# A change to a kernel

A Trainium2 kernel in raw Bass. Each change is traced through the code before it is run; then its result is given, and at the end why.

## The inputs

From the reference program:

~~~python
kernel_name = 'mk_gps_d1_gnn_r8_5c8d10'
~~~

The reference program's inputs, by name, type and shape:

~~~text
x: float32 [1250, 512]
src: int32 [40000]
dst: int32 [40000]
edge_weight1: float32 [40000, 1]
L0_gnn_eps: float32 [4]
L0_gnn_We: float32 [4, 1, 512]
L0_gnn_be: float32 [4, 512]
L0_gnn_W1: float32 [4, 512, 512]
L0_gnn_b1: float32 [4, 512]
L0_gnn_gamma: float32 [4, 512]
L0_gnn_beta: float32 [4, 512]
L0_gnn_W2: float32 [4, 512, 512]
L0_gnn_b2: float32 [4, 512]
L0_mix_Wq: float32 [512, 512]
L0_mix_bq: float32 [512]
L0_mix_Wk: float32 [512, 512]
L0_mix_bk: float32 [512]
L0_mix_Wv: float32 [512, 512]
L0_mix_bv: float32 [512]
L0_mix_Wp: float32 [512, 512]
L0_mix_bp: float32 [512]
L0_ffn_Ws: float32 [512, 8]
L0_ffn_bs: float32 [8]
L0_ffn_W1: float32 [8, 512, 256]
L0_ffn_b1: float32 [8, 256]
L0_ffn_W2: float32 [8, 256, 512]
L0_ffn_b2: float32 [8, 512]
~~~

## The kernel

This version passes the check below. Parts that the changes do not touch are left out, as marked.

~~~python
import concourse.bass as bass
from concourse import mybir
from contextlib import ExitStack
def build_gps_block(nc, io, out):
    f32, i32 = mybir.dt.float32, mybir.dt.int32
    ALU, ACT, AX = mybir.AluOpType, mybir.ActivationFunctionType, mybir.AxisListType
    P = 128
    N, D = io["x"].shape
    E = io["src"].shape[0]
    L = io["L0_gnn_W1"].shape[0]
    NE, _, F = io["L0_ffn_W1"].shape
    HD = D // 8
    EPS = 1e-5
    KD = D // P
    KF = F // P
    NT = -(-N // P)
    LAST = N - (NT - 1) * P
    CUT = [(0, 512), (512, 512), (1024, N - 1024)]
    TILES_OF_CUT = [range(0, 4), range(4, 8), range(8, NT)]
    U = 4
    CE = U * P
    NC = -(-E // CE)
    FULL = E // CE
    TAIL = E - FULL * CE
    assert NC == FULL + 1 and 0 < TAIL <= P and FULL % 3 == 0
    ITER = FULL // 3
    WIN = 32
    NW = -(-N // WIN)
    AW = N + WIN + 2
    FAR = 4000.0
    BIG = 8000.0
    SPANS = [(2 * j, 2) for j in range(NT)] + [(2 * NT + j, 1) for j in range(ITER - 2 * NT)]
    PIECES = len(SPANS)
    OUT_TILES = [range(j * NT // (PIECES - NT), (j + 1) * NT // (PIECES - NT)) for j in range(PIECES - NT)]
    def rows(t):
        return LAST if t == NT - 1 else P
    with ExitStack() as ctx:
        def sb(name, shape, dt=f32):
            return ctx.enter_context(nc.sbuf_tensor(name, shape, dt))
        def sem(name):
            return ctx.enter_context(nc.semaphore(name))
        table = nc.dram_tensor("x_table", [N, D], f32).ap()
        ring = sb("ring", [P, 6 * U * D])
        gathered = ring[:, 0:3 * U * D].rearrange("p (k u d) -> p k u d", k=3, u=U)
        message = ring[:, 3 * U * D:].rearrange("p (k u d) -> p k u d", k=3, u=U)
        xrow = ring[:, 0:NT * D].rearrange("p (t d) -> p t d", t=NT)
        xplus = ring[:, NT * D:2 * NT * D].rearrange("p (t d) -> p t d", t=NT)
        ew1 = ring[:, 0:NE * KD * F].rearrange("p (e k f) -> p e k f", e=NE, k=KD)
        onehot = sb("onehot", [P, (FULL * U + 1) * WIN])
        oh = onehot[:, :].rearrange("p (t j) -> p t j", j=WIN)
        ew2 = onehot[:, 0:NE * KF * D].rearrange("p (e k f) -> p e k f", e=NE, k=KF)
        aggT = sb("aggT", [P, KD, AW])
        hT = [aggT[:, 2 * b:2 * b + 2, 0:N] for b in range(2)]
        xT = sb("xT", [P, KD, N])
# ... lines 55 to 63 left out
        wv = w2
        mix = sb("mix", [P, NT, D])
        edge_rows = mix[0:NC, 0:7, :]
        relT = mix[:, 8, 0:NC * U].rearrange("p (c u) -> p c u", u=U)
        we_bc = sb("we_bc", [P, D])
        b2rows = we_bc[0:NE, :]
        be_bc = sb("be_bc", [P, D])
# ... lines 71 to 73 left out
        xtile = stage[:, 1, :]
        kvblk = sb("kvblk", [P, D])
        ksblk = sb("ksblk", [P, D])
        qkbias = sb("qkbias", [1, 2 * D])
        idxT = sb("idxT", [P, NC + 2, U], i32)
        wT = sb("wT", [P, NC, U])
        remT = sb("remT", [P, NC, U])
        idx_slot = sb("idx_slot", [P, 3, U], i32)
        base_i = sb("base_i", [1, NC], i32)
        left_f = sb("left_f", [1, NC + 1])
        left_i = sb("left_i", [1, 1], i32)
        ident = sb("ident", [P, P])
        iota_i = sb("iota_i", [P, WIN], i32)
        iota = sb("iota", [P, WIN])
        ones = sb("ones", [P, P])
# ... lines 89 to 106 left out
        ps = [ctx.enter_context(nc.psum_tensor(f"ps{i}", [P, 512], f32)) for i in range(8)]
        ident_ready = sem("ident_ready")
        iota_made = sem("iota_made")
# ... lines 110 to 113 left out
        mixw_loaded = sem("mixw_loaded")
# ... lines 115 to 138 left out
        idx_ready = sem("idx_ready")
        gather_go = sem("gather_go")
        got = [sem(f"got{k}") for k in range(3)]
        summed = sem("summed")
        relu_done = sem("relu_done")
        window_done = sem("window_done")
        flushed = sem("flushed")
        slow_idx = sem("slow_idx")
        slow_got = sem("slow_got")
# ... lines 148 to 154 left out
        qkv_done = sem("qkv_done")
# ... lines 156 to 188 left out
        NPAR = L * KD
        @block.sync
        def _(sp):
# ... lines 192 to 203 left out
            sp.dma_start(params_row[4 * NPAR:, :], io["L0_ffn_b1"].rearrange("e (c p) -> (e c) p", p=P)).then_inc(small_loaded, 16)
            sp.dma_start(eps_bc[:, :], io["L0_gnn_eps"].rearrange("(a l) -> a l", a=1).to_broadcast([P, L])).then_inc(small_loaded, 16)
            sp.dma_start(be_bc[:, :], io["L0_gnn_be"][0:1, :].to_broadcast([P, D])).then_inc(be_loaded, 16)
            sp.dma_start(we_bc[:, :], io["L0_gnn_We"][0, :, :].to_broadcast([P, D])).then_inc(we_loaded, 16)
            sp.dma_start(wq, io["L0_mix_Wq"].rearrange("(k p) n -> p k n", p=P)).then_inc(mixw_loaded, 16)
            sp.dma_start(wk, io["L0_mix_Wk"].rearrange("(k p) n -> p k n", p=P)).then_inc(mixw_loaded, 16)
            sp.dma_start(wv[:, :, :], io["L0_mix_Wv"].rearrange("(k p) n -> p k n", p=P)).then_inc(mixw_loaded, 16)
            sp.dma_start(qkbias[:, 0:D], io["L0_mix_bq"].rearrange("(a n) -> a n", a=1)).then_inc(mixw_loaded, 16)
            sp.dma_start(qkbias[:, D:], io["L0_mix_bk"].rearrange("(a n) -> a n", a=1)).then_inc(mixw_loaded, 16)
            sp.dma_start(bv_bc, io["L0_mix_bv"].rearrange("(a n) -> a n", a=1).to_broadcast([P, D])).then_inc(mixw_loaded, 16)
            for t in range(NT):
                sp.wait_ge(xp_ready, t + 1)
                sp.dma_start(table[t * P:t * P + rows(t), :], xplus[0:rows(t), t, :]).then_inc(table_stored[t % 2], 16)
            sp.dma_start(bp_bc[:, :], io["L0_mix_bp"].rearrange("(a n) -> a n", a=1).to_broadcast([P, D])).then_inc(bp_loaded, 16)
            sp.wait_ge(qkv_done, 3 * NT)
            sp.dma_start(wp, io["L0_mix_Wp"].rearrange("(k p) n -> p k n", p=P)).then_inc(wp_loaded, 16)
            sp.dma_start(w2[:, :, :], io["L0_gnn_W2"][0].rearrange("(k p) n -> p k n", p=P)).then_inc(w2_loaded, 16)
# ... lines 221 to 250 left out
        def _(gp):
            gp.memset(xrow[:, NT - 1, :], 0.0).then_inc(pads_ready, 1)
            gp.memset(edge_rows[:, 0, :], 0.0).then_inc(pads_ready, 1)
            gp.memset(edge_rows[:, 1, :].bitcast(i32), int(FAR)).then_inc(pads_ready, 1)
            gp.memset(edge_rows[:, 2, :], 0.0).then_inc(pads_ready, 1)
            gp.memset(ident[:, :], 0.0).then_inc(iota_made, 1)
            gp.memset(ones[:, :], 1.0).then_inc(iota_made, 1)
            gp.iota(iota_i[:, :], [[1, WIN]], base=0, channel_multiplier=0).then_inc(iota_made, 1)
            gp.wait_ge(iota_made, 3)
            gp.affine_select(out=ident[:, :], in_=ident[:, :], compare_op=ALU.not_equal, fill=1.0, base=0,
                             pattern=[[-1, P]], channel_multiplier=1).then_inc(ident_ready, 1)
            def gather(k, u, done):
                gp.indirect_dma_start(out=gathered[:, k, u, :], out_offset=None, in_=table[:, :],
                                      in_offset=bass.IndirectOffsetOnAxis(ap=idx_slot[:, k, u:u + 1], axis=0)
                                      ).then_inc(done, 16)
            def messages(l):
                for b in range(2):
                    gp.wait_ge(table_stored[b], (l + 1) * (NT // 2) * 16)
                gp.wait_ge(idx_ready, l * NC + 3)
                gp.sem_inc(gather_go)
                with gp.Fori(0, ITER) as i:
                    for k in range(3):
                        gp.wait_ge(idx_ready, l * NC + i * 3 + k + 1)
                        gp.sem_inc(gather_go)
                        for u in range(U):
                            gather(k, u, got[k])
                gp.wait_ge(idx_ready, l * NC + FULL + 1)
                gp.sem_inc(gather_go)
                gather(0, 0, got[0])
                left = gp.value_load(left_i[0:1, 0:1], min_val=0, max_val=1)
                with gp.If(left > 0):
                    with gp.Fori(0, NC) as c:
                        gp.wait_ge(slow_idx, l * NC + c + 1)
                        gp.sem_inc(gather_go)
                        for u in range(U):
                            gather(0, u, slow_got)
# ... lines 287 to 293 left out
        def _(v):
            n = [0]
            def step(ins):
                ins.then_inc(dve, 1)
                n[0] += 1
                v.wait_ge(dve, n[0])
            def root_of_var(mvv, cnt, s):
                step(v.tensor_scalar(sc[:, 0, 0:cnt], mvv, EPS, None, ALU.add))
                v.sem_inc(root_in)
                v.wait_ge(act_root, s)
                step(v.reciprocal(sc[:, 2, 0:cnt], sc[:, 1, 0:cnt]))
                step(v.tensor_tensor(sc[:, 4, 0:cnt], sc[:, 0, 0:cnt], sc[:, 2, 0:cnt], ALU.mult))
                step(v.tensor_tensor(sc[:, 5, 0:cnt], sc[:, 4, 0:cnt], sc[:, 2, 0:cnt], ALU.mult))
                step(v.tensor_scalar(sc[:, 6, 0:cnt], sc[:, 5, 0:cnt], -0.5, 1.5, ALU.mult, ALU.add))
                step(v.tensor_tensor(sc[:, 3, 0:cnt], sc[:, 2, 0:cnt], sc[:, 6, 0:cnt], ALU.mult))
# ... lines 309 to 314 left out
            for t in range(NT):
                ins = v.tensor_scalar(xrow[:, t, :], xrow[:, t, :], mv[:, t, 0:1], sc[:, 3, t:t + 1], ALU.subtract, ALU.mult)
                ins.then_inc(ln_ready, 1)
                v.wait_ge(ln_ready, t + 1)
                v.tensor_tensor(xplus[:, t, :], xrow[:, t, :], be_bc[:, :], ALU.add).then_inc(xp_ready, 1)
            v.wait_ge(edges_loaded, 96)
            step(v.tensor_copy(edge_rows[:, 3, :], edge_rows[:, 0, :].bitcast(i32)))
            step(v.tensor_copy(edge_rows[:, 4, :], edge_rows[:, 1, :].bitcast(i32)))
            step(v.tensor_reduce(edge_sc[:, 0:1], edge_rows[:, 4, :], AX.X, ALU.min))
            step(v.tensor_scalar(edge_rows[:, 5, :], edge_rows[:, 4, :], edge_sc[:, 0:1], None, ALU.subtract))
            step(v.tensor_scalar(edge_rows[:, 6, :], edge_rows[:, 5, :], 16.0, BIG, ALU.is_lt, ALU.mult))
            step(v.tensor_tensor(edge_rows[:, 6, :], edge_rows[:, 6, :], edge_rows[:, 4, :], ALU.add))
            step(v.tensor_reduce(edge_sc[:, 1:2], edge_rows[:, 6, :], AX.X, ALU.min))
            v.sem_inc(edges_ready)
            v.wait_ge(iota_made, 3)
            step(v.tensor_copy(iota[:, :], iota_i[:, :]))
            def chunked(m):
                return ps[m][:, 0:U * NC].rearrange("p (u c) -> p c u", u=U)
            v.wait_ge(edgeT, 4)
            step(v.tensor_copy(idxT[:, 0:NC, :], chunked(0)))
            step(v.tensor_copy(idxT[:, NC:NC + 2, :], idxT[:, 1:3, :]))
            v.sem_inc(idxT_ready)
            step(v.tensor_copy(wT[:, :, :], chunked(1)))
            step(v.tensor_copy(relT, chunked(2)))
            step(v.tensor_copy(remT[:, :, :], chunked(3)))
            v.wait_ge(edgeT, 5)
            step(v.tensor_copy(base_i[:, :], ps[4][0:1, 0:NC]))
            step(v.tensor_copy(left_f[:, 0:NC], ps[4][0:1, P:P + NC]))
            step(v.tensor_reduce(left_f[:, NC:NC + 1], left_f[:, 0:NC], AX.X, ALU.min))
            step(v.tensor_scalar(left_i[:, :], left_f[:, NC:NC + 1], FAR, None, ALU.is_lt))
            step(v.tensor_copy(params[:, :], ps[5][:, 0:4 * NPAR + NE * KF]))
            nt1 = FULL * U + 1
            rel = mix[:, 8, 0:nt1].unsqueeze(2).to_broadcast([P, nt1, WIN])
            step(v.tensor_tensor(oh, iota[:, :].unsqueeze(1).to_broadcast([P, nt1, WIN]), rel, ALU.is_equal))
            step(v.memset(oh[:, :, 16:32], 0.0))
            v.wait_ge(small_loaded, 96)
            step(v.tensor_scalar(eps1[:, :], eps_bc[:, :], 1.0, None, ALU.add))
            step(v.memset(aggT[:, :, N:AW], 0.0))
# ... lines 353 to 358 left out
            v.sem_inc(slow_add)
            v.sem_inc(prep_done)
            prep_steps = n[0]
            def add_edges(l, k, c, uses, first, tiles=U):
                v.wait_ge(got[k], uses)
                for u in range(tiles):
                    ins = v.scalar_tensor_tensor(out=gathered[:, k, u, :], in0=we_bc[:, :], scalar=wT[:, bass.ds(c, 1), u:u + 1].rearrange("p a b -> p (a b)"),
                                                 in1=gathered[:, k, u, :], op0=ALU.mult, op1=ALU.add)
                ins.then_inc(summed, 1)
            def flush(l, k, c):
                base = v.value_load(base_i[0:1, bass.ds(c, 1)], min_val=0, max_val=N - 1)
                v.wait_ge(window_done, l * NC + c + 4)
                v.wait_ge(flushed, l * (NC + 1) + 3 + c)
                at = aggT[:, :, bass.ds(base, WIN)]
                v.tensor_tensor(at, ps[k][:, 0:KD * WIN].rearrange("p (a b) -> p a b", a=KD), at, ALU.add).then_inc(flushed, 1)
            GOT0 = ITER * U * 16 + 16
            GOT = ITER * U * 16
            def piece(l, lo, count):
                with v.Fori(lo, lo + count) as i:
                    for k in range(3):
                        c = i * 3 + k
                        add_edges(l, k, c, l * (GOT0 if k == 0 else GOT) + i * (U * 16) + U * 16, 0)
                        flush(l, (k + 1) % 3, c - 2)
            def messages(l, beside):
                v.wait_ge(we_loaded, l * 16 + 16)
                add_edges(l, 0, 0, l * GOT0 + U * 16, 0)
                add_edges(l, 1, 1, l * GOT + U * 16, 0)
                add_edges(l, 2, 2, l * GOT + U * 16, 0)
                flush(l, 0, 0)
                if beside:
                    for j, (lo, count) in enumerate(SPANS):
                        if j >= NT:
                            beside(j)
                        first = 1 if j == 0 else 0
                        piece(l, lo + first, count - first)
                        if j < NT:
                            beside(j)
                else:
                    piece(l, 1, ITER - 1)
                add_edges(l, 0, FULL, (l + 1) * GOT0, 0, tiles=1)
                for c in range(FULL - 2, NC):
                    flush(l, c % 3, c)
            def general(l):
                left = v.value_load(left_i[0:1, 0:1], min_val=0, max_val=1)
                with v.If(left > 0):
                    with v.Fori(0, NC) as c:
                        v.wait_ge(slow_got, (l * NC + c + 1) * U * 16)
                        for u in range(U):
                            ins = v.scalar_tensor_tensor(out=gathered[:, 0, u, :], in0=we_bc[:, :], scalar=wT[:, bass.ds(c, 1), u:u + 1].rearrange("p a b -> p (a b)"),
                                                         in1=gathered[:, 0, u, :], op0=ALU.mult, op1=ALU.add)
                        ins.then_inc(slow_sum, 1)
                        v.wait_ge(slow_add, (l * NC + c) * (2 * NW + 1) + 1)
                        v.tensor_copy(f_rem[:, :], remT[:, bass.ds(c, 1), :].rearrange("p a u -> p (a u)")).then_inc(slow_add, 1)
                        with v.Fori(0, NW) as w:
                            done = (l * NC + c) * (2 * NW + 1) + w * 2
                            v.wait_ge(slow_add, done + 2)
                            v.tensor_tensor(f_oh[:, :, :], iota[:, :].unsqueeze(1).to_broadcast([P, U, WIN]),
                                            f_rem[:, :].unsqueeze(2).to_broadcast([P, U, WIN]), ALU.is_equal).then_inc(slow_oh, 1)
                            v.wait_ge(slow_oh, (l * NC + c) * NW + w + 1)
                            v.tensor_scalar(f_rem[:, :], f_rem[:, :], float(WIN), None, ALU.subtract).then_inc(slow_add, 1)
                            v.wait_ge(slow_win, (l * NC + c) * NW + w + 1)
                            at = aggT[:, :, bass.ds(w * WIN, WIN)]
                            v.tensor_tensor(at, ps[0][:, 0:KD * WIN].rearrange("p (a b) -> p a b", a=KD), at, ALU.add).then_inc(slow_add, 1)
            def batch_norm(l, base):
                n0 = [0]
                def bstep(ins):
                    ins.then_inc(dve, 1)
                    n0[0] += 1
                    v.wait_ge(dve, base + n0[0])
# ... lines 428 to 446 left out
            def attention(j):
                if j < NT:
                    r = rows(j)
                    for m, (bank, shape, dst) in enumerate(((3, None, None), (4, None, None))):
                        v.wait_ge(qkv_done, 3 * j + m + 1)
                        pr = P if m == 0 else r
                        src = ps[bank][0:pr, :]
                        if m == 0 and r < P:
                            src = src.rearrange("p (c n) -> p c n", n=P)[:, :, 0:r]
                        tmp = mixtmp[0:pr, 0, :]
                        o = mix[0:pr, j, :] if m == 0 else mixtmp[0:pr, 1, :]
                        if m == 0 and r < P:
                            tmp = tmp.rearrange("p (c n) -> p c n", n=P)[:, :, 0:r]
                            o = o.rearrange("p (c n) -> p c n", n=P)[:, :, 0:r]
                        if m == 1 and j > 0:
                            v.wait_ge(kv_done, j)
                        v.tensor_scalar(tmp, src, 0.0, None, ALU.min).then_inc(mix_t, 1)
                        v.wait_ge(mix_exp, 2 * j + m + 1)
                        step(v.scalar_tensor_tensor(out=o, in0=src, scalar=0.0, in1=tmp, op0=ALU.max, op1=ALU.add))
                    v.wait_ge(qkv_done, 3 * j + 3)
                    step(v.tensor_tensor(mixtmp[0:r, 2, :], ps[5][0:r, :], bv_bc[0:r, :], ALU.add))
                    v.sem_inc(mix_kv_in)
                    v.wait_ge(kv_done, j + 1)
                    kvp = ps[6][:, :].rearrange("p (a e) -> p a e", e=P)
                    if j == 0:
                        step(v.tensor_copy(kvacc, kvp))
                        step(v.tensor_copy(ksum[:, :], ps[7][:, 0:KD]))
                    else:
                        step(v.tensor_tensor(kvacc, kvp, kvacc, ALU.add))
                        step(v.tensor_tensor(ksum[:, :], ps[7][:, 0:KD], ksum[:, :], ALU.add))
                    v.sem_inc(kv_taken)
                    if j == NT - 1:
                        step(v.memset(kvblk[:, :], 0.0))
                        step(v.memset(ksblk[:, :], 0.0))
                        for h in range(2):
                            q = slice(h * HD, (h + 1) * HD)
                            step(v.tensor_copy(kvblk[q, :].rearrange("p (a e) -> p a e", e=P)[:, :, q], kvacc[q, :, q]))
                            for a in range(KD):
                                step(v.tensor_scalar(ksblk[q, a * P + h * HD:a * P + (h + 1) * HD], ones[q, 0:HD], ksum[q, a:a + 1], None, ALU.mult))
                        v.sem_inc(kvblk_ready)
                else:
                    for t in OUT_TILES[j - NT]:
                        r = rows(t)
                        num, den = ps[3], ps[4]
                        cols = lambda ap: ap.rearrange("p (c n) -> p c n", n=P)[:, :, 0:r]
                        v.wait_ge(nd_done, t + 1)
                        step(v.reciprocal(cols(mixtmp[:, 3, :]), cols(den[:, :])))
                        step(v.tensor_tensor(cols(mix[:, t, :]), cols(num[:, :]), cols(mixtmp[:, 3, :]), ALU.mult))
                        v.sem_inc(att_ready)
                        v.wait_ge(proj_done, t + 1)
                        if t == 0:
                            v.wait_ge(bp_loaded, 16)
                        step(v.tensor_tensor(mix[0:r, t, :], ps[5][0:r, :], bp_bc[0:r, :], ALU.add))
                        v.wait_ge(xtile_loaded, 16 * (t + 1))
                        step(v.tensor_tensor(mix[0:r, t, :], mix[0:r, t, :], xtile[0:r, :], ALU.add))
                        v.sem_inc(mix_done)
            def stage_rows(l):
                v.wait_ge(be_loaded, l * 16 + 16)
                for t in range(NT):
                    r = rows(t)
                    v.wait_ge(rowT, (l - 1) * NT + t + 1)
                    v.wait_ge(table_stored[t % 2], (l * (NT // 2) + t // 2) * 16)
                    v.tensor_tensor(stage[0:r, t % 2, :], ps[t % 2][0:r, :], be_bc[0:r, :], ALU.add).then_inc(staged, 1)
                for k in range(KD):
                    ins = v.tensor_scalar(aggT[:, k, 0:N], xT[:, k, :], eps1[:, bass.ds(l, 1)], None, ALU.mult)
                    ins.then_inc(flushed, 1) if k == KD - 1 else None
# ... lines 513 to 577 left out
        def _(a):
            def root(s, src, dst):
                a.wait_ge(root_in, s)
                a.activation(dst, src, ACT.Sqrt).then_inc(act_root, 1)
            root(1, sc[:, 0, :], sc[:, 1, :])
            for t in range(NT):
                r = rows(t)
                a.wait_ge(prepT, t + 1)
                a.activation(xT[:, :, t * P:t * P + r], ps[6 + t % 2][:, :].rearrange("p (c n) -> p c n", n=P)[:, :, 0:r], ACT.Copy).then_inc(xnT_ready, 1)
            a.wait_ge(idxT_ready, 1)
            for k in range(3):
                a.activation(idx_slot[:, k, :], idxT[:, k, :], ACT.Copy).then_inc(idx_ready, 1)
            def relu(l, k, c, tiles=U):
                a.wait_ge(summed, l * NC + c + 1)
                a.wait_ge(window_done, l * NC + c + 1)
                a.activation(message[:, k, 0:tiles, :], gathered[:, k, 0:tiles, :], ACT.Relu).then_inc(relu_done, 1)
            def piece(l, lo, count):
                with a.Fori(lo, lo + count) as i:
                    for k in range(3):
                        relu(l, k, i * 3 + k)
                        a.wait_ge(relu_done, l * NC + i * 3 + k + 1)
                        a.activation(idx_slot[:, k, :], idxT[:, bass.ds(i * 3 + k + 3, 1), :].rearrange("p a u -> p (a u)"), ACT.Copy).then_inc(idx_ready, 1)
            def last_chunk(l):
                relu(l, 0, FULL, tiles=1)
                a.wait_ge(relu_done, l * NC + NC)
                a.activation(idx_slot[:, 0, :], idxT[:, 0, :], ACT.Copy).then_inc(idx_ready, 1)
            def general(l):
                left = a.value_load(left_i[0:1, 0:1], min_val=0, max_val=1)
                with a.If(left > 0):
                    with a.Fori(0, NC) as c:
                        a.wait_ge(idx_ready, l * NC + NC + 3)
                        a.activation(idx_slot[:, 0, :], idxT[:, bass.ds(c, 1), :].rearrange("p a u -> p (a u)"), ACT.Copy).then_inc(slow_idx, 1)
                        a.wait_ge(slow_sum, l * NC + c + 1)
                        a.activation(message[:, 0, :, :], gathered[:, 0, :, :], ACT.Relu).then_inc(slow_relu, 1)
                        a.wait_ge(slow_win, (l * NC + c + 1) * NW)
                    a.activation(idx_slot[:, 0, :], idxT[:, 0, :], ACT.Copy)
            def dense(l):
                for fo in range(KD):
                    root(l * 4 + fo + 2, sc[:, 0, 0:1], sc[:, 1, 0:1])
                    a.wait_ge(shift_ready, l * 4 + fo + 1)
                    for s, (lo, w) in enumerate(CUT):
                        a.activation(zT[:, fo, lo:lo + w], ps[2 + 3 * (fo % 2) + s][:, 0:w], ACT.Relu,
                                     bias=sc[:, 4, fo:fo + 1], scale=sc[:, 3, fo:fo + 1]).then_inc(z_ready, 1)
                for s, (lo, w) in enumerate(CUT):
                    for fo in range(KD):
                        g = s * KD + fo
                        a.wait_ge(mm2_done, l * 12 + g + 1)
                        a.activation(xT[:, fo, lo:lo + w], ps[2 + g % 6][:, 0:w], ACT.Relu, bias=cur[:, 3, fo:fo + 1]).then_inc(x_ready, 1)
            for j, (lo, count) in enumerate(SPANS):
                piece(0, lo, count)
                if j < NT:
                    r = rows(j)
                    for m in range(2):
# ... lines 631 to 633 left out
                            tmp = tmp.rearrange("p (c n) -> p c n", n=P)[:, :, 0:r]
                        a.wait_ge(mix_t, 2 * j + m + 1)
                        a.activation(tmp, tmp, ACT.Exp).then_inc(mix_exp, 1)
            last_chunk(0)
            general(0)
            dense(0)
            with a.Fori(1, L) as l:
                piece(l, 0, ITER)
                last_chunk(l)
                general(l)
                dense(l)
            root(L * 4 + 2, sc[:, 0, :], sc[:, 1, :])
# ... lines 646 to 660 left out
        def _(pe):
            def mm(o, lhsT, rhs, start, stop):
                return nc.tensor.matmul(o, lhsT, rhs, start=start, stop=stop)
            for _ in range(3):
                pe.sem_inc(window_done)
            pe.wait_ge(ident_ready, 1)
            for t in range(NT):
                r = rows(t)
# ... lines 669 to 682 left out
            npar = 4 * NPAR + NE * KF
            pe.transpose(ps[5][:, 0:npar], params_row[:, :], ident[0:npar, 0:npar]).then_inc(edgeT, 1)
            pe.wait_ge(prep_done, 1)
            def windows(l, k, c, tiles=U):
                pe.wait_ge(relu_done, l * NC + c + 1)
                pe.wait_ge(flushed, l * (NC + 1) + c + 1)
                for q in range(KD):
                    for u in range(tiles):
                        ins = mm(ps[k][:, q * WIN:(q + 1) * WIN], message[:, k, u, q * P:(q + 1) * P],
                                 oh[:, bass.ds(c * U + u, 1), :].rearrange("p a j -> p (a j)"), u == 0, u == tiles - 1)
                ins.then_inc(window_done, 1)
            def piece(l, lo, count):
                with pe.Fori(lo, lo + count) as i:
                    for k in range(3):
                        windows(l, k, i * 3 + k)
            def general(l):
                left = pe.value_load(left_i[0:1, 0:1], min_val=0, max_val=1)
                with pe.If(left > 0):
                    with pe.Fori(0, NC) as c:
                        pe.wait_ge(slow_relu, l * NC + c + 1)
                        pe.sem_inc(slow_go)
                        with pe.Fori(0, NW) as w:
                            pe.wait_ge(slow_oh, (l * NC + c) * NW + w + 1)
                            for q in range(KD):
                                for u in range(U):
                                    ins = mm(ps[0][:, q * WIN:(q + 1) * WIN], message[:, 0, u, q * P:(q + 1) * P], f_oh[:, u, :], u == 0, u == U - 1)
                            ins.then_inc(slow_win, 1)
                    pe.wait_ge(slow_add, (l + 1) * NC * (2 * NW + 1) + 1)
            def attention(j):
                if j < NT:
                    r = rows(j)
                    cols = slice(j * P, j * P + r)
                    if j == 0:
                        pe.wait_ge(mixw_loaded, 96)
                    if j > 0:
                        pe.wait_ge(mix_kv_in, j)
                    for c in range(KD):
                        for k in range(KD):
                            mm(ps[3][:, c * P:c * P + r], wq[:, k, c * P:(c + 1) * P], xT[:, k, cols], k == 0, False)
                        ins = mm(ps[3][:, c * P:c * P + r], qkbias[:, c * P:(c + 1) * P], ones[0:1, 0:r], False, True)
                    ins.then_inc(qkv_done, 1)
                    for k in range(KD):
                        mm(ps[4][0:r, :], xT[:, k, cols], wk[:, k, :], k == 0, False)
                    mm(ps[4][0:r, :], ones[0:1, 0:r], qkbias[:, D:], False, True).then_inc(qkv_done, 1)
                    for k in range(KD):
                        ins = mm(ps[5][0:r, :], xT[:, k, cols], wv[:, k, :], k == 0, k == KD - 1)
                    ins.then_inc(qkv_done, 1)
                else:
                    if j == NT:
                        pe.wait_ge(kvblk_ready, 1)
                        pe.wait_ge(wp_loaded, 16)
                    for t in OUT_TILES[j - NT]:
                        r = rows(t)
                        if t > 0:
                            pe.wait_ge(mix_done, t)
                        for bank, blk in ((3, kvblk), (4, ksblk)):
                            for c in range(KD):
                                ins = mm(ps[bank][:, c * P:c * P + r], blk[:, c * P:(c + 1) * P], mix[:, t, c * P:c * P + r], True, True)
                        ins.then_inc(nd_done, 1)
                        pe.wait_ge(att_ready, t + 1)
                        for k in range(KD):
                            ins = mm(ps[5][0:r, :], mix[:, t, k * P:k * P + r], wp[:, k, :], k == 0, k == KD - 1)
                        ins.then_inc(proj_done, 1)
            def key_value(j):
                r = rows(j)
                pe.wait_ge(mix_kv_in, j + 1)
                if j > 0:
                    pe.wait_ge(kv_taken, j)
                for c in range(KD):
                    mm(ps[6][:, c * P:(c + 1) * P], mixtmp[0:r, 1, c * P:(c + 1) * P], mixtmp[0:r, 2, c * P:(c + 1) * P], True, True)
                    ins = mm(ps[7][:, c:c + 1], mixtmp[0:r, 1, c * P:(c + 1) * P], ones[0:r, 0:1], True, True)
                ins.then_inc(kv_done, 1)
            def dense(l):
                pe.wait_ge(flushed, (l + 1) * (NC + 1) + 2)
                pe.wait_ge(w1_loaded, l * 16 + 16)
                for fo in range(KD):
                    if fo >= 2:
                        pe.wait_ge(z_ready, l * 12 + 3 * (fo - 1))
                    for k in range(KD):
                        for s, (lo, w) in enumerate(CUT):
                            ins = mm(ps[2 + 3 * (fo % 2) + s][:, 0:w], w1[:, k, fo * P:(fo + 1) * P], aggT[:, k, lo:lo + w], k == 0, k == KD - 1)
                    ins.then_inc(mm1_done, 1)
                pe.wait_ge(z_ready, (l + 1) * 12)
                pe.wait_ge(w2_loaded, l * 16 + 16)
                for s, (lo, w) in enumerate(CUT):
                    for fo in range(KD):
                        g = s * KD + fo
                        if g >= 6:
                            pe.wait_ge(x_ready, l * 12 + g - 5)
                        for k in range(KD):
                            ins = mm(ps[2 + g % 6][:, 0:w], w2[:, k, fo * P:(fo + 1) * P], zT[:, k, lo:lo + w], k == 0, k == KD - 1)
                        ins.then_inc(mm2_done, 1)
                    if s > 0:
                        rows_of(l, s - 1)
                rows_of(l, len(CUT) - 1)
            def rows_of(l, s):
                pe.wait_ge(x_ready, l * 12 + (s + 1) * KD)
                for t in TILES_OF_CUT[s]:
                    r = rows(t)
                    if t >= 2:
                        free_rows(l, t)
                    for c in range(KD):
                        ins = pe.transpose(ps[t % 2][0:r, c * P:(c + 1) * P], xT[:, c, t * P:t * P + r], ident[:, :])
                    ins.then_inc(rowT, 1)
            def free_rows(l, t):
                if last[0]:
                    pe.wait_ge(x2_ready, t - 1)
                else:
                    pe.wait_ge(staged, l * NT + t - 1)
            last = [False]
            for j, (lo, count) in enumerate(SPANS):
                attention(j)
                piece(0, lo, count)
                if j < NT:
                    key_value(j)
            windows(0, 0, FULL, tiles=1)
            general(0)
            dense(0)
            with pe.Fori(1, L - 1) as l:
                piece(l, 0, ITER)
                windows(l, 0, FULL, tiles=1)
                general(l)
                dense(l)
            last[0] = True
            piece(L - 1, 0, ITER)
            windows(L - 1, 0, FULL, tiles=1)
            general(L - 1)
            dense(L - 1)
            pe.wait_ge(b2_loaded, 48)
# ... lines 812 to 864 left out
def kernel(**inputs):
# ... lines 866 to 870 left out
    arrays, io = {}, {}
    for name in inputs:
        a = _np.ascontiguousarray(inputs[name])
        arrays[f"in_{name}"] = a
        io[name] = nc.dram_tensor(f"in_{name}", a.shape, _mybir.dt.from_np(a.dtype), kind="ExternalInput").ap()
    shape = inputs["x"].shape
    out = nc.dram_tensor("out_0", shape, _mybir.dt.float32, kind="ExternalOutput").ap()
# ... lines 878 to 881 left out
~~~

## The check

Each version is built for the chip and then run in the instruction-level simulator with its race detector on. The run must end, and the outputs must be finite and agree with the reference within bounds. A version can fail by a data race, a semaphore race, a deadlock, NaN or inf, wrong values, a read of memory that it has not written, or a refusal by the build. The simulator fills memory that was never written with NaN and refuses most reads of bytes that still belong to an earlier tile.

## Change 1, to the kernel above

~~~diff
--- before.py
+++ after.py
@@ -22,16 +22,15 @@
     NC = -(-E // CE)
     FULL = E // CE
     TAIL = E - FULL * CE
-    assert NC == FULL + 1 and 0 < TAIL <= P and FULL % 3 == 0
-    ITER = FULL // 3
+    STEP = 6
+    assert NC == FULL + 1 and 0 < TAIL <= P and FULL % STEP == 0
+    ITER = FULL // STEP
     WIN = 32
     NW = -(-N // WIN)
     AW = N + WIN + 2
     FAR = 4000.0
     BIG = 8000.0
-    SPANS = [(2 * j, 2) for j in range(NT)] + [(2 * NT + j, 1) for j in range(ITER - 2 * NT)]
-    PIECES = len(SPANS)
-    OUT_TILES = [range(j * NT // (PIECES - NT), (j + 1) * NT // (PIECES - NT)) for j in range(PIECES - NT)]
+    OUT_TILES = [range(j * NT // (ITER - NT), (j + 1) * NT // (ITER - NT)) for j in range(ITER - NT)]
     def rows(t):
         return LAST if t == NT - 1 else P
     with ExitStack() as ctx:
@@ -46,9 +45,8 @@
         xrow = ring[:, 0:NT * D].rearrange("p (t d) -> p t d", t=NT)
         xplus = ring[:, NT * D:2 * NT * D].rearrange("p (t d) -> p t d", t=NT)
         ew1 = ring[:, 0:NE * KD * F].rearrange("p (e k f) -> p e k f", e=NE, k=KD)
-        onehot = sb("onehot", [P, (FULL * U + 1) * WIN])
-        oh = onehot[:, :].rearrange("p (t j) -> p t j", j=WIN)
-        ew2 = onehot[:, 0:NE * KF * D].rearrange("p (e k f) -> p e k f", e=NE, k=KF)
+        ew2 = sb("ew2", [P, NE, KF, D])
+        onehot = sb("onehot", [P, 3, U, WIN])
         aggT = sb("aggT", [P, KD, AW])
         hT = [aggT[:, 2 * b:2 * b + 2, 0:N] for b in range(2)]
         xT = sb("xT", [P, KD, N])
@@ -64,7 +62,6 @@
         wv = w2
         mix = sb("mix", [P, NT, D])
         edge_rows = mix[0:NC, 0:7, :]
-        relT = mix[:, 8, 0:NC * U].rearrange("p (c u) -> p c u", u=U)
         we_bc = sb("we_bc", [P, D])
         b2rows = we_bc[0:NE, :]
         be_bc = sb("be_bc", [P, D])
@@ -74,10 +71,14 @@
         xtile = stage[:, 1, :]
         kvblk = sb("kvblk", [P, D])
         ksblk = sb("ksblk", [P, D])
-        qkbias = sb("qkbias", [1, 2 * D])
+        q_bias = kvblk[0:1, :]
+        k_bias = ksblk[0:1, :]
+        parts = sb("parts", [P, 2, D])
+        fold = sb("fold", [P, WIN])
         idxT = sb("idxT", [P, NC + 2, U], i32)
         wT = sb("wT", [P, NC, U])
         remT = sb("remT", [P, NC, U])
+        relT = sb("relT", [P, NC, U])
         idx_slot = sb("idx_slot", [P, 3, U], i32)
         base_i = sb("base_i", [1, NC], i32)
         left_f = sb("left_f", [1, NC + 1])
@@ -141,6 +142,8 @@
         got = [sem(f"got{k}") for k in range(3)]
         summed = sem("summed")
         relu_done = sem("relu_done")
+        parts_done = sem("parts_done")
+        parts_out = sem("parts_out")
         window_done = sem("window_done")
         flushed = sem("flushed")
         slow_idx = sem("slow_idx")
@@ -208,8 +211,8 @@
             sp.dma_start(wq, io["L0_mix_Wq"].rearrange("(k p) n -> p k n", p=P)).then_inc(mixw_loaded, 16)
             sp.dma_start(wk, io["L0_mix_Wk"].rearrange("(k p) n -> p k n", p=P)).then_inc(mixw_loaded, 16)
             sp.dma_start(wv[:, :, :], io["L0_mix_Wv"].rearrange("(k p) n -> p k n", p=P)).then_inc(mixw_loaded, 16)
-            sp.dma_start(qkbias[:, 0:D], io["L0_mix_bq"].rearrange("(a n) -> a n", a=1)).then_inc(mixw_loaded, 16)
-            sp.dma_start(qkbias[:, D:], io["L0_mix_bk"].rearrange("(a n) -> a n", a=1)).then_inc(mixw_loaded, 16)
+            sp.dma_start(q_bias, io["L0_mix_bq"].rearrange("(a n) -> a n", a=1)).then_inc(mixw_loaded, 16)
+            sp.dma_start(k_bias, io["L0_mix_bk"].rearrange("(a n) -> a n", a=1)).then_inc(mixw_loaded, 16)
             sp.dma_start(bv_bc, io["L0_mix_bv"].rearrange("(a n) -> a n", a=1).to_broadcast([P, D])).then_inc(mixw_loaded, 16)
             for t in range(NT):
                 sp.wait_ge(xp_ready, t + 1)
@@ -257,6 +260,11 @@
             gp.memset(ones[:, :], 1.0).then_inc(iota_made, 1)
             gp.iota(iota_i[:, :], [[1, WIN]], base=0, channel_multiplier=0).then_inc(iota_made, 1)
             gp.wait_ge(iota_made, 3)
+            gp.memset(fold[:, :], 0.0).then_inc(iota_made, 1)
+            for g in range(U):
+                gp.wait_ge(iota_made, 4 + g)
+                gp.affine_select(out=fold[:, :], in_=fold[:, :], compare_op=ALU.not_equal, fill=1.0, base=-WIN * g,
+                                 pattern=[[-1, WIN]], channel_multiplier=1).then_inc(iota_made, 1)
             gp.affine_select(out=ident[:, :], in_=ident[:, :], compare_op=ALU.not_equal, fill=1.0, base=0,
                              pattern=[[-1, P]], channel_multiplier=1).then_inc(ident_ready, 1)
             def gather(k, u, done):
@@ -269,11 +277,11 @@
                 gp.wait_ge(idx_ready, l * NC + 3)
                 gp.sem_inc(gather_go)
                 with gp.Fori(0, ITER) as i:
-                    for k in range(3):
-                        gp.wait_ge(idx_ready, l * NC + i * 3 + k + 1)
+                    for kk in range(STEP):
+                        gp.wait_ge(idx_ready, l * NC + i * STEP + kk + 1)
                         gp.sem_inc(gather_go)
                         for u in range(U):
-                            gather(k, u, got[k])
+                            gather(kk % 3, u, got[kk % 3])
                 gp.wait_ge(idx_ready, l * NC + FULL + 1)
                 gp.sem_inc(gather_go)
                 gather(0, 0, got[0])
@@ -322,7 +330,7 @@
             step(v.tensor_copy(edge_rows[:, 4, :], edge_rows[:, 1, :].bitcast(i32)))
             step(v.tensor_reduce(edge_sc[:, 0:1], edge_rows[:, 4, :], AX.X, ALU.min))
             step(v.tensor_scalar(edge_rows[:, 5, :], edge_rows[:, 4, :], edge_sc[:, 0:1], None, ALU.subtract))
-            step(v.tensor_scalar(edge_rows[:, 6, :], edge_rows[:, 5, :], 16.0, BIG, ALU.is_lt, ALU.mult))
+            step(v.tensor_scalar(edge_rows[:, 6, :], edge_rows[:, 5, :], float(WIN), BIG, ALU.is_lt, ALU.mult))
             step(v.tensor_tensor(edge_rows[:, 6, :], edge_rows[:, 6, :], edge_rows[:, 4, :], ALU.add))
             step(v.tensor_reduce(edge_sc[:, 1:2], edge_rows[:, 6, :], AX.X, ALU.min))
             v.sem_inc(edges_ready)
@@ -335,7 +343,7 @@
             step(v.tensor_copy(idxT[:, NC:NC + 2, :], idxT[:, 1:3, :]))
             v.sem_inc(idxT_ready)
             step(v.tensor_copy(wT[:, :, :], chunked(1)))
-            step(v.tensor_copy(relT, chunked(2)))
+            step(v.tensor_copy(relT[:, :, :], chunked(2)))
             step(v.tensor_copy(remT[:, :, :], chunked(3)))
             v.wait_ge(edgeT, 5)
             step(v.tensor_copy(base_i[:, :], ps[4][0:1, 0:NC]))
@@ -343,10 +351,6 @@
             step(v.tensor_reduce(left_f[:, NC:NC + 1], left_f[:, 0:NC], AX.X, ALU.min))
             step(v.tensor_scalar(left_i[:, :], left_f[:, NC:NC + 1], FAR, None, ALU.is_lt))
             step(v.tensor_copy(params[:, :], ps[5][:, 0:4 * NPAR + NE * KF]))
-            nt1 = FULL * U + 1
-            rel = mix[:, 8, 0:nt1].unsqueeze(2).to_broadcast([P, nt1, WIN])
-            step(v.tensor_tensor(oh, iota[:, :].unsqueeze(1).to_broadcast([P, nt1, WIN]), rel, ALU.is_equal))
-            step(v.memset(oh[:, :, 16:32], 0.0))
             v.wait_ge(small_loaded, 96)
             step(v.tensor_scalar(eps1[:, :], eps_bc[:, :], 1.0, None, ALU.add))
             step(v.memset(aggT[:, :, N:AW], 0.0))
@@ -359,7 +363,10 @@
             v.sem_inc(slow_add)
             v.sem_inc(prep_done)
             prep_steps = n[0]
-            def add_edges(l, k, c, uses, first, tiles=U):
+            def add_edges(l, k, c, uses, tiles=U):
+                v.wait_ge(parts_done, l * NC + c + 1)
+                v.tensor_tensor(onehot[:, k, :, :], iota[:, :].unsqueeze(1).to_broadcast([P, U, WIN]),
+                                relT[:, bass.ds(c, 1), :].rearrange("p a u -> p (a u)").unsqueeze(2).to_broadcast([P, U, WIN]), ALU.is_equal)
                 v.wait_ge(got[k], uses)
                 for u in range(tiles):
                     ins = v.scalar_tensor_tensor(out=gathered[:, k, u, :], in0=we_bc[:, :], scalar=wT[:, bass.ds(c, 1), u:u + 1].rearrange("p a b -> p (a b)"),
@@ -367,36 +374,33 @@
                 ins.then_inc(summed, 1)
             def flush(l, k, c):
                 base = v.value_load(base_i[0:1, bass.ds(c, 1)], min_val=0, max_val=N - 1)
-                v.wait_ge(window_done, l * NC + c + 4)
+                v.wait_ge(window_done, l * NC + c + 3)
                 v.wait_ge(flushed, l * (NC + 1) + 3 + c)
                 at = aggT[:, :, bass.ds(base, WIN)]
-                v.tensor_tensor(at, ps[k][:, 0:KD * WIN].rearrange("p (a b) -> p a b", a=KD), at, ALU.add).then_inc(flushed, 1)
-            GOT0 = ITER * U * 16 + 16
-            GOT = ITER * U * 16
-            def piece(l, lo, count):
-                with v.Fori(lo, lo + count) as i:
-                    for k in range(3):
-                        c = i * 3 + k
-                        add_edges(l, k, c, l * (GOT0 if k == 0 else GOT) + i * (U * 16) + U * 16, 0)
-                        flush(l, (k + 1) % 3, c - 2)
+                v.tensor_tensor(at, ps[2][:, k * P:(k + 1) * P].rearrange("p (a b) -> p a b", a=KD), at, ALU.add).then_inc(flushed, 1)
+            GOT = FULL // 3 * U * 16
+            GOT0 = GOT + 16
+            def message_step(l, i, first=False):
+                for kk in range(STEP):
+                    k = kk % 3
+                    add_edges(l, k, i * STEP + kk, l * (GOT0 if k == 0 else GOT) + (i * (STEP // 3) + kk // 3 + 1) * (U * 16))
+                    if not (first and kk < 3):
+                        flush(l, k, i * STEP + kk - 3)
             def messages(l, beside):
                 v.wait_ge(we_loaded, l * 16 + 16)
-                add_edges(l, 0, 0, l * GOT0 + U * 16, 0)
-                add_edges(l, 1, 1, l * GOT + U * 16, 0)
-                add_edges(l, 2, 2, l * GOT + U * 16, 0)
-                flush(l, 0, 0)
                 if beside:
-                    for j, (lo, count) in enumerate(SPANS):
-                        if j >= NT:
-                            beside(j)
-                        first = 1 if j == 0 else 0
-                        piece(l, lo + first, count - first)
-                        if j < NT:
-                            beside(j)
+                    for i in range(ITER):
+                        if i >= NT:
+                            beside(i)
+                        message_step(l, i, first=i == 0)
+                        if i < NT:
+                            beside(i)
                 else:
-                    piece(l, 1, ITER - 1)
-                add_edges(l, 0, FULL, (l + 1) * GOT0, 0, tiles=1)
-                for c in range(FULL - 2, NC):
+                    message_step(l, 0, first=True)
+                    with v.Fori(1, ITER) as i:
+                        message_step(l, i)
+                add_edges(l, 0, FULL, (l + 1) * GOT0, tiles=1)
+                for c in range(FULL - 3, NC):
                     flush(l, c % 3, c)
             def general(l):
                 left = v.value_load(left_i[0:1, 0:1], min_val=0, max_val=1)
@@ -589,18 +593,37 @@
                 a.activation(idx_slot[:, k, :], idxT[:, k, :], ACT.Copy).then_inc(idx_ready, 1)
             def relu(l, k, c, tiles=U):
                 a.wait_ge(summed, l * NC + c + 1)
+                a.wait_ge(parts_done, l * NC + c + 1)
+                a.activation(message[:, k, 0:tiles, :], gathered[:, k, 0:tiles, :], ACT.Relu).then_inc(relu_done, 1)
+            def parts_copy(l, c, b, groups=U):
+                a.wait_ge(parts_done, l * NC + c + 4)
                 a.wait_ge(window_done, l * NC + c + 1)
-                a.activation(message[:, k, 0:tiles, :], gathered[:, k, 0:tiles, :], ACT.Relu).then_inc(relu_done, 1)
-            def piece(l, lo, count):
-                with a.Fori(lo, lo + count) as i:
-                    for k in range(3):
-                        relu(l, k, i * 3 + k)
-                        a.wait_ge(relu_done, l * NC + i * 3 + k + 1)
-                        a.activation(idx_slot[:, k, :], idxT[:, bass.ds(i * 3 + k + 3, 1), :].rearrange("p a u -> p (a u)"), ACT.Copy).then_inc(idx_ready, 1)
-            def last_chunk(l):
+                q = slice(0, groups * WIN)
+                a.activation(parts[q, b, :], ps[b][q, :], ACT.Copy).then_inc(parts_out, 1)
+            def message_step(l, i, first=False):
+                for kk in range(STEP):
+                    c, k = i * STEP + kk, kk % 3
+                    relu(l, k, c)
+                    a.wait_ge(relu_done, l * NC + c + 1)
+                    at = idxT[:, bass.ds(c + 3, 1), :].rearrange("p a u -> p (a u)")
+                    a.activation(idx_slot[:, k, :], at, ACT.Copy).then_inc(idx_ready, 1)
+                    if not (first and kk == 0):
+                        parts_copy(l, c - 1, (kk + 1) % 2)
+            def messages(l, beside):
+                message_step(l, 0, first=True)
+                if beside:
+                    for i in range(ITER):
+                        if i > 0:
+                            message_step(l, i)
+                        beside(i)
+                else:
+                    with a.Fori(1, ITER) as i:
+                        message_step(l, i)
                 relu(l, 0, FULL, tiles=1)
                 a.wait_ge(relu_done, l * NC + NC)
                 a.activation(idx_slot[:, 0, :], idxT[:, 0, :], ACT.Copy).then_inc(idx_ready, 1)
+                parts_copy(l, FULL - 1, (FULL - 1) % 2)
+                parts_copy(l, FULL, FULL % 2, groups=1)
             def general(l):
                 left = a.value_load(left_i[0:1, 0:1], min_val=0, max_val=1)
                 with a.If(left > 0):
@@ -623,8 +646,7 @@
                         g = s * KD + fo
                         a.wait_ge(mm2_done, l * 12 + g + 1)
                         a.activation(xT[:, fo, lo:lo + w], ps[2 + g % 6][:, 0:w], ACT.Relu, bias=cur[:, 3, fo:fo + 1]).then_inc(x_ready, 1)
-            for j, (lo, count) in enumerate(SPANS):
-                piece(0, lo, count)
+            def attention(j):
                 if j < NT:
                     r = rows(j)
                     for m in range(2):
@@ -634,12 +656,11 @@
                             tmp = tmp.rearrange("p (c n) -> p c n", n=P)[:, :, 0:r]
                         a.wait_ge(mix_t, 2 * j + m + 1)
                         a.activation(tmp, tmp, ACT.Exp).then_inc(mix_exp, 1)
-            last_chunk(0)
+            messages(0, attention)
             general(0)
             dense(0)
             with a.Fori(1, L) as l:
-                piece(l, 0, ITER)
-                last_chunk(l)
+                messages(l, None)
                 general(l)
                 dense(l)
             root(L * 4 + 2, sc[:, 0, :], sc[:, 1, :])
@@ -662,6 +683,9 @@
             def mm(o, lhsT, rhs, start, stop):
                 return nc.tensor.matmul(o, lhsT, rhs, start=start, stop=stop)
             for _ in range(3):
+                pe.sem_inc(parts_done)
+            for _ in range(2):
+                pe.sem_inc(parts_out)
                 pe.sem_inc(window_done)
             pe.wait_ge(ident_ready, 1)
             for t in range(NT):
@@ -683,18 +707,39 @@
             npar = 4 * NPAR + NE * KF
             pe.transpose(ps[5][:, 0:npar], params_row[:, :], ident[0:npar, 0:npar]).then_inc(edgeT, 1)
             pe.wait_ge(prep_done, 1)
-            def windows(l, k, c, tiles=U):
+            def group_sums(l, k, b, c, tiles=U):
                 pe.wait_ge(relu_done, l * NC + c + 1)
+                pe.wait_ge(parts_out, l * NC + c + 1)
+                for u in range(tiles):
+                    ins = mm(ps[b][u * WIN:(u + 1) * WIN, :], onehot[:, k, u, :],
+                             message[:, k, u, :], True, True)
+                ins.then_inc(parts_done, 1)
+            def fold_groups(l, k, b, c, groups=U):
+                pe.wait_ge(parts_out, l * NC + c + 3)
                 pe.wait_ge(flushed, l * (NC + 1) + c + 1)
-                for q in range(KD):
-                    for u in range(tiles):
-                        ins = mm(ps[k][:, q * WIN:(q + 1) * WIN], message[:, k, u, q * P:(q + 1) * P],
-                                 oh[:, bass.ds(c * U + u, 1), :].rearrange("p a j -> p (a j)"), u == 0, u == tiles - 1)
+                q = slice(0, groups * WIN)
+                for m in range(KD):
+                    ins = mm(ps[2][:, k * P + m * WIN:k * P + (m + 1) * WIN], parts[q, b, m * P:(m + 1) * P], fold[q, :], True, True)
                 ins.then_inc(window_done, 1)
-            def piece(l, lo, count):
-                with pe.Fori(lo, lo + count) as i:
-                    for k in range(3):
-                        windows(l, k, i * 3 + k)
+            def message_step(l, i, first=False):
+                for kk in range(STEP):
+                    c = i * STEP + kk
+                    group_sums(l, kk % 3, kk % 2, c)
+                    if not (first and kk == 0):
+                        fold_groups(l, (kk + 2) % 3, (kk + 1) % 2, c - 1)
+            def messages(l, before, after):
+                if before:
+                    for i in range(ITER):
+                        before(i)
+                        message_step(l, i, first=i == 0)
+                        after(i)
+                else:
+                    message_step(l, 0, first=True)
+                    with pe.Fori(1, ITER) as i:
+                        message_step(l, i)
+                group_sums(l, 0, FULL % 2, FULL, tiles=1)
+                fold_groups(l, (FULL - 1) % 3, (FULL - 1) % 2, FULL - 1)
+                fold_groups(l, 0, FULL % 2, FULL, groups=1)
             def general(l):
                 left = pe.value_load(left_i[0:1, 0:1], min_val=0, max_val=1)
                 with pe.If(left > 0):
@@ -719,11 +764,11 @@
                     for c in range(KD):
                         for k in range(KD):
                             mm(ps[3][:, c * P:c * P + r], wq[:, k, c * P:(c + 1) * P], xT[:, k, cols], k == 0, False)
-                        ins = mm(ps[3][:, c * P:c * P + r], qkbias[:, c * P:(c + 1) * P], ones[0:1, 0:r], False, True)
+                        ins = mm(ps[3][:, c * P:c * P + r], q_bias[:, c * P:(c + 1) * P], ones[0:1, 0:r], False, True)
                     ins.then_inc(qkv_done, 1)
                     for k in range(KD):
                         mm(ps[4][0:r, :], xT[:, k, cols], wk[:, k, :], k == 0, False)
-                    mm(ps[4][0:r, :], ones[0:1, 0:r], qkbias[:, D:], False, True).then_inc(qkv_done, 1)
+                    mm(ps[4][0:r, :], ones[0:1, 0:r], k_bias, False, True).then_inc(qkv_done, 1)
                     for k in range(KD):
                         ins = mm(ps[5][0:r, :], xT[:, k, cols], wv[:, k, :], k == 0, k == KD - 1)
                     ins.then_inc(qkv_done, 1)
@@ -744,6 +789,8 @@
                             ins = mm(ps[5][0:r, :], mix[:, t, k * P:k * P + r], wp[:, k, :], k == 0, k == KD - 1)
                         ins.then_inc(proj_done, 1)
             def key_value(j):
+                if j >= NT:
+                    return
                 r = rows(j)
                 pe.wait_ge(mix_kv_in, j + 1)
                 if j > 0:
@@ -790,22 +837,15 @@
                 else:
                     pe.wait_ge(staged, l * NT + t - 1)
             last = [False]
-            for j, (lo, count) in enumerate(SPANS):
-                attention(j)
-                piece(0, lo, count)
-                if j < NT:
-                    key_value(j)
-            windows(0, 0, FULL, tiles=1)
+            messages(0, attention, key_value)
             general(0)
             dense(0)
             with pe.Fori(1, L - 1) as l:
-                piece(l, 0, ITER)
-                windows(l, 0, FULL, tiles=1)
+                messages(l, None, None)
                 general(l)
                 dense(l)
             last[0] = True
-            piece(L - 1, 0, ITER)
-            windows(L - 1, 0, FULL, tiles=1)
+            messages(L - 1, None, None)
             general(L - 1)
             dense(L - 1)
             pe.wait_ge(b2_loaded, 48)
~~~

### Trace

1. Hunks in order.
- Constants: STEP 6, ITER = FULL//6, SPANS gone, OUT_TILES over ITER-NT entries.
- Buffers: `ew2` gets its own tensor. `onehot` shrinks to [P,3,U,WIN]. `relT` leaves `mix[:, 8]`. `parts` and `fold` are new. `qkbias` becomes row 0 of `kvblk` and `ksblk`.
- Semaphores: `parts_done` and `parts_out` are new, with start values 3 and 2; `window_done` starts at 2 instead of 3.
- sync: two bias DMAs are retargeted.
- gpsimd: `fold` is built; the gather loop has six steps.
- vector: the window limit goes from 16 to 32, the one-hot is made per chunk, and flush reads `ps[2]` at column k*P.
- scalar: `relu` waits on `parts_done`; `parts_copy` moves ps[0]/ps[1] into `parts`.
- tensor: `group_sums` writes ps[0]/ps[1], and `fold_groups` writes three column slots of ps[2]. `key_value` returns early for j >= NT.

2. Space. `ew2` fitted inside the old `onehot`, so splitting it out costs at most the new small buffers: onehot 1536 B, parts 4096 B, fold 128 B and relT 16*NC B, less 4096 B for qkbias. The old `onehot` was larger than `ew2` by more than these add, so use shrinks; no total can be formed.

3. Does ITER divide properly? The old ITER minus 2*NT had to be positive. If FULL is a multiple of 6, the old ITER is even, so the difference is at least 2 and the new ITER-NT is at least 1. Whether FULL is a multiple of 6 depends on E: `src` has 40000 entries, so FULL is 78, which is.

4. `fold`. The select value is p - j - 32g, filled with 1 where it is zero, for g = 0..3. This gives four stacked 32x32 identities. Each select waits for `iota_made` 4+g, the count left by the one before. Does PE see the last one? PE waits for `ident_ready`, which is raised by a later Pool instruction. Each core takes its share in order, and completion needs all eight cores, so the earlier select has finished. Closed.

5. Who writes `q_bias` before PE reads it? The DMAs into `kvblk[0:1]` and `ksblk[0:1]` count towards `mixw_loaded` 96, which PE awaits. The DVE memset of these buffers at j = NT-1 comes after `qkv_done` 3*NT. Closed on the printed lines.

6. One-hot slots. Chunk c waits for `parts_done >= l*NC+c+1`. With start 3, `group_sums(c-3)` leaves exactly that value. At c=3 slot 0 waits for 4, meaning chunk 0 is done. At a layer change, chunk FULL (slot 0) is followed by chunk 0 (slot 0). DVE has already flushed FULL, and that flush waits for a fold behind `group_sums(FULL)`. PE reads the one-hot after `relu_done`, which follows `summed`, raised by a later DVE instruction. Closed.

7. Partial sums. `group_sums` writes ps[b] at partitions 0, 32, 64 and 96, each [32,512], so one bank across its four quadrants. It waits for `parts_out >= c+1`; with start 2 that means the copy of c-2 is done. `parts_copy(c)` waits for `parts_done` c+4 (sums of c) and `window_done` c+1 (fold of c-2). `fold_groups(c)` waits for `parts_out` c+3 (copy of c). ACT and PE agree on b: chunk c-1 uses (kk+1)%2 in both. At the layer change b=0 repeats, but the fold of FULL waits for FULL's copy before PE goes on. The tail uses 32 rows throughout. Closed.

8. Counts. got[k] grows by 64 every third chunk, with `(i*2 + kk//3 + 1)*64` matching. The tail adds 16, matching GOT0. `window_done` starts at 2, so flush at c+3 means fold(c) is done. The last flush leaves `flushed` at l*(NC+1)+3+NC, the value `dense` awaits. Any left-out wait on `window_done` cannot be judged here.

9. Deadlock. DVE in step 0 flushes chunks 0..2 at kk 3..5. Those need folds 0..2, which need relus 1..3, already summed. PE ends step 0 with `group_sums(5)` and `fold_groups(4)`; the latter needs flush(1) and copy(4), and ACT issues copy(4) after relu(5). Then attention(0) on DVE finds its qkv sums, which PE issued before step 0, and ACT's Exp follows its own step 0. For j >= NT, PE and DVE both place attention before the step. At the end, fold(FULL) needs flush(FULL-3), which DVE issues after the tail's sums. No cycle.

10. Values. The fold product is parts^T times the stacked identity: 128 features by 32 window rows, the layout flush adds. Limit 32 matches the window width, and row 6 marks the same set as handled. AW leaves room for 32 columns past N. Closed.

11. Now ps[2]. The old code gave each k its own bank, `ps[k]`. Now all three slots are columns 0..383 of a single bank, written with `ps[2][:, k * P + m * WIN:...]` by PE and read with `ps[2][:, k * P:(k + 1) * P]` by DVE. Can PE write one slot while DVE reads another? For c=6, DVE runs add_edges(6), then flush(3), reading slot 0. Of PE's folds, that flush waits for fold(3) only.

PE's fold(4) writes slot 1. It waits for `parts_out >= 7`, meaning copy(4), and `flushed >= 5`, meaning flush(1). It follows `group_sums(5)`, which needs summed(5). DVE gives summed(5) before add_edges(6) and flush(3). So fold(4) is ordered after fold(3) and flush(1), and nothing orders it against flush(3).

12. Does some other chain close it? fold(5) follows `group_sums(6)`, so summed(6), which DVE raises just before issuing flush(3); that pair is not ordered either. fold(6) follows summed(7), issued behind flush(3) on the same queue, and waits for `flushed` 7, so its own slot is safe. The byte ranges therefore never clash, but the bank does.

The Trainium skill's PSUM page says any two engines on one bank and 32-partition quadrant at once collide, disjoint columns included, and asks for guarding by bank. Both accesses span all 128 partitions, so different quadrants do not rescue it.

Timing is not far apart either. After summed(5), ACT needs a 2048-element relu and a 512-element copy before fold(4), while DVE needs a one-hot and four 512-element operations before flush(3). By the engine rates both take roughly three microseconds.

13. Weighing. Slot, parity and count checks close, and no stall or wrong sum was found. The exposed access is PE's fold into `ps[2]` beside DVE's flush of another slot in that bank; `flushed >= c+1` allows a lag of three chunks, which suits separate banks. The forecast is an unordered PSUM bank conflict. The remaining doubt is whether the overlap is reported for disjoint columns.

Verdict before the run: it fails with a data race (chance of passing: 39 in 100).

### Result

The version failed with a data race.

~~~text
PsumBankConflict: PSUM bank conflict (core 0): PE WRITE(ps2) and the earlier DVE READ(ps2) both use PSUM bank 2, partitions 0-31, and nothing orders them: the earlier instruction is DVE instruction #91 and engine PE is only synchronized with DVE instructions through #85.
Prior Instruction I-777 : DVE TensorTensor out=[dt.float32@aggT_set:R[DVE_tmp_780][[5136, 128], [1284, 4], [1, 32]]] in=[dt.float32@ps2_set:[[512, 128], [1, 128]], dt.float32@aggT_set:R[DVE_tmp_780][[5136, 128], [1284, 4], [1, 32]]] op=AluOpType.add  update:S[flushed]++1
Current Instruction I-6010 :  PE Matmult wait:S[flushed]>=2 out=[dt.float32@ps2_set+128:[[512, 128], [1, 32]]] in=[dt.float32@fold_set:[[32, 128], [1, 32]], dt.float32@parts_set+512:[[1024, 128], [1, 128]]] start_tensor_calc=True stop_tensor_calc=True tile_size=(128, 128) tile_position=(0, 0) 
~~~

## Trying a fix

Step 11 found this fault; the message shows it at fold(1), writing ps2+128 behind `flushed`>=2, beside flush(0)'s read. Each fold must await the preceding flush; flushing two chunks behind keeps that flush before `beside`, whose `kv_done` wait would otherwise deadlock. Layer 0 leaves no spare bank.

~~~diff
--- before.py
+++ after.py
@@ -385,6 +385,6 @@
                     k = kk % 3
                     add_edges(l, k, i * STEP + kk, l * (GOT0 if k == 0 else GOT) + (i * (STEP // 3) + kk // 3 + 1) * (U * 16))
-                    if not (first and kk < 3):
-                        flush(l, k, i * STEP + kk - 3)
+                    if not (first and kk < 2):
+                        flush(l, (kk + 1) % 3, i * STEP + kk - 2)
             def messages(l, beside):
                 v.wait_ge(we_loaded, l * 16 + 16)
@@ -401,5 +401,5 @@
                         message_step(l, i)
                 add_edges(l, 0, FULL, (l + 1) * GOT0, tiles=1)
-                for c in range(FULL - 3, NC):
+                for c in range(FULL - 2, NC):
                     flush(l, c % 3, c)
             def general(l):
@@ -717,5 +717,5 @@
             def fold_groups(l, k, b, c, groups=U):
                 pe.wait_ge(parts_out, l * NC + c + 3)
-                pe.wait_ge(flushed, l * (NC + 1) + c + 1)
+                pe.wait_ge(flushed, l * (NC + 1) + c + 3)
                 q = slice(0, groups * WIN)
                 for m in range(KD):
~~~

With `flushed` at 3 before chunk 0, c+3 means flush(c-1) has finished, so folds and flushes of bank 2 alternate. The new risk is a stall: fold(6i+4) needs flush(6i+3), now issued before attention(i), and flush(c-2) needs only sums up to c-1, so no cycle appears. The tail starts at FULL-2 and keeps the totals. Left-out waits on `window_done`, now starting at 2, remain the main doubt. Chance of passing: 80 in 100.

The patched version passed the check.

The run confirms that fold and flush of bank 2 now alternate without stalling; it was not run on a chip. This cures the fault, giving up the overlap of a fold with the flushes of the two preceding chunks; the three column slots remain but are no longer needed. "now issued before attention(i)" holds for i < NT; later, attention(i) precedes the whole step. "needs only sums" omits the copy and fold. `flushed` starting at 3 partly rests on left-out lines.

## Why change 1 failed

The deciding rule, in the message and on the Trainium skill's PSUM page, orders two engines by bank and quadrant, disjoint columns included. Before the change `ps[k]` gave each slot its own bank, so `flushed` at `c + 1`, which covers only flush(c-3), was enough. On a chip the fault does harm only if the accesses overlap: PSUM_COLLISION and wrong read data.

The trace in hindsight. Steps 11 and 12 decided it. Step 11's example, fold(4) beside flush(3), has the same one-chunk gap as the reported pair, but its claim that nothing orders them is false in layer 0: there DVE runs attention(0) before flush(3), and it waits for `kv_done`, which PE raises in `key_value(0)` behind fold(4). From layer 1 on they are unordered. The step also passes over flush(2), which DVE issues between summed(5) and flush(3): nothing orders fold(4) against it in any layer, layer 0 included. The counts in steps 6 to 8 recompute correctly.

The result settles step 13's doubt: disjoint columns are reported. Step 12's timing estimate leaves out flush(2), and in layer 0 attention(0), which DVE runs between summed(5) and flush(3); it was not needed, since the checker reports the missing order. The patched version ran to the end, so FULL's divisibility in step 3 holds and no left-out wait from step 8 stalled it. Step 9's no-cycle finding was run to the end only with the shorter flush lag.

To carry over. When slots that each had a PSUM bank are packed into columns of one bank, recount every wait by bank and quadrant: each engine's access must be ordered, before or after, against every other engine's access to any slot there, not only to its own slot.
